# A change to a kernel

A Trainium2 kernel in raw Bass. Each change is traced through the code before it is run; then its result is given, and at the end why.

## The inputs

From the reference program:

~~~python
kernel_name = 'mk_gnn_resnorm_d2_gnn_r32_5ffcd7'
_drawn_inputs = setup_inputs
def setup_inputs(seed: int=0):
    np.random.seed(seed)
    _w = jnp.asarray
    def _rec_inputs():
        import jax
        import jax.numpy as jnp
        _gk = jax.random.key(seed)
        x = -0.000202 + 1 * jax.random.normal(jax.random.fold_in(_gk, 1), (3125, 128), jnp.float32)
        _s = jax.random.randint(jax.random.fold_in(_gk, 2), (50000,), 0, 3125, jnp.int32)
        _d = jax.random.randint(jax.random.fold_in(_gk, 3), (50000,), 0, 3125, jnp.int32)
        _loop = jnp.arange(3125, dtype=jnp.int32)
        src = jnp.concatenate([_s, _d, _loop])
        dst = jnp.concatenate([_d, _s, _loop])
        _o = jnp.argsort(dst, stable=True)
        src = src[_o]
        dst = dst[_o]
        return (x, src, dst)
    x, src, dst = _rec_inputs()
    def _L0_gnn_setup():
        import jax, jax.numpy as jnp
        import numpy as np
        K = 3
        ALPHA = 0.5
        key = jax.random.key(seed)
        k1, k2, k3, k4 = jax.random.split(key, 4)
        N, E, D_IN, D_OUT = (50000, 20000, 128, 128)
        h = jax.random.normal(k1, (N, D_IN), dtype=jnp.float32)
        W = jax.random.normal(k2, (D_OUT, D_IN), dtype=jnp.float32) * (1.0 / np.sqrt(D_IN))
        src = jax.random.randint(k3, (E,), 0, N, dtype=jnp.int64)
        dst = jax.random.randint(k4, (E,), 0, N, dtype=jnp.int64)
        return {'h': h, 'W': W, 'src': src, 'dst': dst}
    _L0_gnn_all = _L0_gnn_setup()
    _L0_gnn_in = {k: v for k, v in _L0_gnn_all.items() if k in ('W',)}
    del _L0_gnn_all
    def _L1_gnn_setup():
        import jax, jax.numpy as jnp
        import numpy as np
        N_NODES = 50000
        N_EDGES = 25000
        H = 128
        LN_EPS = 1e-05
        key = jax.random.key(seed)
        ks = jax.random.split(key, 8)
        x = jax.random.normal(ks[0], (N_NODES, H), dtype=jnp.float32)
        edge_index = jax.random.randint(ks[1], (2, N_EDGES), 0, N_NODES, dtype=jnp.int64)
        W1 = jax.random.normal(ks[2], (2 * H, H), dtype=jnp.float32) * 0.02
        b1 = jnp.zeros((H,), dtype=jnp.float32)
        W2 = jax.random.normal(ks[3], (H, 1), dtype=jnp.float32) * 0.02
        b2 = jnp.zeros((1,), dtype=jnp.float32)
        gamma = jnp.ones((H,), dtype=jnp.float32)
        beta = jnp.zeros((H,), dtype=jnp.float32)
        return {'x': x, 'edge_index': edge_index, 'W1': W1, 'b1': b1, 'W2': W2, 'b2': b2, 'gamma': gamma, 'beta': beta}
    _L1_gnn_all = _L1_gnn_setup()
    _L1_gnn_in = {k: v for k, v in _L1_gnn_all.items() if k in ('W1', 'b1', 'W2', 'b2', 'gamma', 'beta')}
    del _L1_gnn_all
    return {'x': x, 'src': src, 'dst': dst, 'L0_gnn_W': _L0_gnn_in['W'], 'L1_gnn_W1': _L1_gnn_in['W1'], 'L1_gnn_b1': _L1_gnn_in['b1'], 'L1_gnn_W2': _L1_gnn_in['W2'], 'L1_gnn_b2': _L1_gnn_in['b2'], 'L1_gnn_gamma': _L1_gnn_in['gamma'], 'L1_gnn_beta': _L1_gnn_in['beta']}
def setup_inputs(seed=0):
    import zlib
    import numpy as np
    out = dict(_drawn_inputs(seed))
    spreads = {'L1_gnn_b1': (0.0, 0.8), 'L1_gnn_gamma': (1.0, 0.2), 'L1_gnn_beta': (0.0, 0.1)}
    factors = {'L1_gnn_W1': 5.882, 'L1_gnn_W2': 5.657}
    for name, (base, spread) in spreads.items():
        noise = np.random.default_rng([zlib.crc32(name.encode()), seed]).standard_normal(out[name].shape)
        drawn = base * np.exp(spread * noise) if base else spread * noise
        out[name] = jnp.asarray(drawn.astype(out[name].dtype))
    for name, factor in factors.items():
        out[name] = (out[name] * factor).astype(out[name].dtype)
    return out
~~~

## The kernel

This version passes the check below. Parts that the changes do not touch are left out, as marked.

~~~python
import concourse.bass as bass
from concourse import mybir
from contextlib import ExitStack
def gnn_kernel(nc, x, src, dst, w0, w1, b1, w2, b2, gamma, beta, out):
    f32, i32 = mybir.dt.float32, mybir.dt.int32
    f16, f8 = mybir.dt.float16, mybir.dt.float8e4
    ALU, ACT = mybir.AluOpType, mybir.ActivationFunctionType
    ET = mybir.EngineType
    P = 128
    N, D = x.shape
    E = src.shape[0]
    NB = -(-N // P)
    NPAD = NB * P
    JW = 20
    CODES = NB * JW
    TPB = 4
    BPS = 4
    TPS = TPB * BPS
    BE = TPB * P
    SB = -(-E // (TPS * P))
    T = SB * TPS
    NBAT = SB * BPS
    TILES = -(-E // P)
    BATCHES = -(-TILES // TPB)
    TB = -(-T // P)
    QR = P // BPS
    LN_EPS = 1e-5
    USCALE = 32.0
    NM = 8
    GROUP = 5
    assert D == P and CODES <= 512 and NB % 2 == 1 and SB % 2 == 1 and N + QR <= NPAD and SB >= 5
    MAKER = "GGAGDGAGDGAGDGAG"
    assert len(MAKER) == TPS
    def tiles_in(n):
        return min(TPS, TILES - n * TPS) if isinstance(n, int) else TPS
    def tiles_of(b):
        return min(TPB, TILES - b * TPB) if isinstance(b, int) else TPB
    def batches_in(n):
        return min(BPS, BATCHES - n * BPS) if isinstance(n, int) else BPS
    def made(n, i):
        return n * MAKER.count(MAKER[i]) + MAKER[:i + 1].count(MAKER[i])
    ctx = ExitStack()
    with ctx:
        def sb(name, shape, dt):
            return ctx.enter_context(nc.sbuf_tensor(name, shape, dt))
        def sem(name):
            return ctx.enter_context(nc.semaphore(name))
        bank = [ctx.enter_context(nc.psum_tensor(f"bank{i}", [P, 512], f32)) for i in range(8)]
        src_table = nc.dram_tensor("src_table", (NPAD, 2 * D), f32, kind="Internal").ap()
        tgt_table = nc.dram_tensor("tgt_table", (NPAD, D), f32, kind="Internal").ap()
        xs = sb("xs", [P, NB, D], f32)
        hx_words = sb("hx", [P, max(NB * D, 3 * TB * P)], f32)
        hx = hx_words[:, 0:NB * D].rearrange("p (b k) -> p b k", k=D)
        ys_words = sb("ys", [P, max(NB * D, 2 * TB * P)], f32)
        ys = ys_words[:, 0:NB * D].rearrange("p (b k) -> p b k", k=D)
        UW = 2 * D + 2
        u0_words, u1_words = (sb(f"U{k}", [P, max(NB * UW // 2, 2 * TB * P)], f32) for k in range(2))
        U = [u[:, 0:NB * UW // 2].bitcast(f16).rearrange("p (b k) -> p b k", k=UW)
             for u in (u0_words, u1_words)]
        u8 = mybir.dt.uint8
        region = sb("region", [P, max(NB * NPAD // 4, 2 * TPS * 2 * D + 8192)], f32)
        count = region[:, 0:NB * NPAD // 4].bitcast(f8).rearrange("p (h d) -> p h d", h=NB)
        count_bytes = region[:, 0:NB * NPAD // 4].bitcast(u8).rearrange("p (h d) -> p h d", h=NB)
        LEFT = range((TILES - TPB) // TPB, BATCHES)
        def carve(block, taken, sizes, dt=f32):
            words = 1
            for n in sizes:
                words *= n
            view = block[:, taken[0]:taken[0] + words]
            taken[0] += words
            view = view.bitcast(dt) if dt != f32 else view
            if len(sizes) == 1:
                return view
            if len(sizes) == 2:
                return view.rearrange("p (a b) -> p a b", b=sizes[1])
            return view.rearrange("p (a b c) -> p a b c", b=sizes[1], c=sizes[2])
        taken = [0]
        G = carve(region, taken, [2 * TPS, 2 * D])
        dstb = [carve(region, taken, [BE], i32) for _ in range(2)]
        ohT = [carve(region, taken, [BE]) for _ in range(2)]
        qwin = [carve(region, taken, [D]) for _ in range(2)]
        ohJ = [carve(region, taken, [TPS, JW]) for _ in range(2)]
        S = [carve(region, taken, [TPB, D]) for _ in range(2)]
        fa = carve(region, taken, [GROUP, D])
        fb = carve(region, taken, [GROUP, D])
        res = [carve(region, taken, [GROUP, D]) for _ in range(2)]
        aggT = sb("aggT", [P, max(NPAD, 3 * TB * P)], f32)
        rows = carve(ys_words, [0], [2, TB, P], i32)
        ints = carve(u1_words, [0], [2, TB * P], i32)
        rowf = carve(hx_words, [0], [3, TB * P])
        colf = carve(aggT, [0], [3, TB * P])
        meta = sb("meta", [P, SB, 3, TPS], f32)
        CODE, LOW, HIGH = range(3)
        jT = sb("jT", [P, T], f32)
        idxf = sb("idxf", [P, T], f32)
        idx = sb("idx", [P, T], i32)
        basebc = sb("basebc", [P, NBAT], f32)
        base = [sb(f"base{k}", [1, NBAT + 4], i32) for k in range(3)]
        rowid = sb("rowid", [P, SB], f32)
        shared_at = sb("shared_at", [1, NBAT + 4], i32)
        shared_is = sb("shared_is", [P, NBAT + 1], f32)
        step_f = sb("step_f", [P, NBAT], f32)
        column = sb("column", [P, NB, 1], f32)
        now = sb("now", [P, 3, TPS], f32)
        now_g = sb("now_g", [P, TPS], f32)
        now_a = sb("now_a", [P, TPS], f32)
        away = [sb(f"away{i}", [P, P], f16) for i in range(2)]
        one = sb("one", [P, 1], f32)
        iota = sb("iota", [P, 512], f16)
        ident = sb("ident", [P, P], f32)
        ones = sb("ones", [1, P], f32)
        place = sb("place", [P, 1], f32)
        eps = sb("eps", [P, 1], f32)
        w0s = sb("w0s", [P, D], f32)
        w0T = sb("w0T", [P, D], f32)
        w1s = sb("w1s", [P, 2, D], f32)
        vec = sb("vec", [P, 4, D], f32)
        B1, W2, GAMMA, BETA = range(4)
        b2s = sb("b2s", [P, 1], f32)
        M = [sb(f"M{i}", [P, CODES], f16) for i in range(NM)]
        L = [sb(f"L{i}", [P, P], f16) for i in range(NM)]
        H = [sb(f"H{i}", [P, NM, NB], f16) for i in range(TPS // NM)]
        stage = [sb(f"stage{i}", [P, NB, JW], f8) for i in range(2)]
        deg = sb("deg", [P, NB], f32)
        rt = sb("rt", [P, NB], f32)
        nout = sb("nout", [P, NB], f32)
        su = sb("su", [P, NB], f32)
# ... lines 128 to 165 left out
        now_ready = sem("now_ready")
        code_ready = sem("code_ready")
        low_ready = {maker: sem(f"low_ready_{maker}") for maker in "DGA"}
        now_g_ready = sem("now_g_ready")
        now_a_ready = sem("now_a_ready")
        away_ready = sem("away_ready")
        hi_ready = sem("hi_ready")
        tile_done = sem("tile_done")
        carried = sem("carried")
# ... lines 175 to 218 left out
        block = ctx.enter_context(nc.Block())
        def chained(eng, name, before, length):
            done = [0]
            def link(ins=None):
                if ins is None:
                    assert done[0] == length, (name, done[0])
                    return
                done[0] += 1
                ins.then_inc(chain[name], 1)
                eng.wait_ge(chain[name], before + done[0])
            return link
        def load_four(engine, table, n, most):
            _, vals = nc.values_load_multi_w_load_instructions(
                table[0:1, bass.ds(n * BPS, BPS)], engines=[engine], min_val=0, max_val=most,
                skip_runtime_bounds_check_because="targets lie in 0..N-1, padding is N, places are clamped")
            return vals
        def in_pairs(eng, body, first, end, peeled=1):
            for n in range(first, first + peeled):
                body(n, n % 2)
            if end - first > peeled:
                with eng.Fori(first + peeled, end - 1, 2) as i:
                    body(i, 1)
                    body(i + 1, 0)
        def hold(eng, n):
            if not is_static(n):
                eng.nop(nofuse=True)
        def blk(a, b):
            return a[:, bass.ds(b, 1), :].rearrange("p o k -> p (o k)")
        def is_static(n):
            return isinstance(n, int)
        HALVES = [(0, min(4, TB))] + ([(4, TB)] if TB > 4 else [])
        GROUPS = [(g, min(g + GROUP, NB)) for g in range(0, NB, GROUP)]
        def stores(p, end):
            return 16 * sum((min(e, N // P) > a) + (min(e, N // P) < e)
                            for g, (a, e) in enumerate(GROUPS[:end]) if g % 2 == p)
        @block.sync
        def _(sp):
# ... lines 256 to 258 left out
            for a, ap in enumerate((src, dst)):
# ... lines 260 to 265 left out
                if E % P:
                    sp.dma_start(rows[full:full + 1, a, whole, 0:E % P],
                                 ap[at + full * P:E].rearrange("(p i) -> p i", p=1)).then_inc(idx_loaded, 16)
            whole = N // P
            sp.wait_ge(pads_set, 3)
# ... lines 271 to 280 left out
            def tables(b, p):
                sp.wait_ge(y_ready, b + 1)
                hold(sp, b)
                sp.dma_start(src_table[bass.ds(b * P, P), D:2 * D], yb[p][:, :]).then_inc(y_tabled[p], 16)
                sp.wait_ge(p_ready, b + 1)
                hold(sp, b)
                sp.dma_start(src_table[bass.ds(b * P, P), 0:D], Ps[p][:, :]).then_inc(p_tabled[p], 16)
                sp.wait_ge(q_ready, b + 1)
                hold(sp, b)
                sp.dma_start(tgt_table[bass.ds(b * P, P), :], Qs[p][:, :]).then_inc(q_tabled[p], 16)
            in_pairs(sp, tables, 0, NB)
            for p in range(2):
                sp.wait_ge(q_tabled[p], 16 * ((NB + 1 - p) // 2))
            def window(n, p):
# ... lines 295 to 303 left out
                for q in range(batches_in(n)):
                    at = n * (BPS * BE) + q * BE
                    size = min(E - at, BE) if is_static(n) else BE
                    if size > 0:
                        sp.dma_start(dstb[p][q * QR:(q + 1) * QR, 0:size],
                                     dst[bass.ds(at, size)].rearrange("(o e) -> o e", o=1)
                                     .broadcast_to([QR, size])).then_inc(win_loaded[p], 16)
            in_pairs(sp, window, 0, SB - 2, 3)
            window(SB - 2, 1)
# ... lines 313 to 322 left out
            for p in range(min(2, len(GROUPS))):
                sp.wait_ge(stored[p], stores(p, len(GROUPS)))
        @block.gpsimd
        def _(g):
            nc.gpsimd.memset(rows[:, 0, E // (P * P):TB, :], NPAD).then_inc(pads_set, 1)
            nc.gpsimd.memset(rows[:, 1, E // (P * P):TB, :], N).then_inc(pads_set, 1)
            nc.gpsimd.memset(xs[:, NB - 1, :], 0.0).then_inc(pads_set, 1)
            nc.gpsimd.memset(ident[:, :], 0.0).then_inc(ident_zero, 1)
            nc.gpsimd.iota(iota[:, :], pattern=[[1, 512]], base=0, channel_multiplier=0,
                           allow_small_or_imprecise_dtypes=True)
            nc.gpsimd.memset(ones[:, :], 1.0)
            nc.gpsimd.memset(eps[:, :], LN_EPS)
            nc.gpsimd.memset(one[:, :], 1.0)
            nc.gpsimd.iota(place[:, :], pattern=[[0, 1]], base=0, channel_multiplier=1,
                           allow_small_or_imprecise_dtypes=True)
            nc.gpsimd.memset(U[0][:, :, 2 * D:2 * D + 2], 1.0)
            g.wait_ge(ident_zero, 1)
            nc.gpsimd.affine_select(out=ident[:, :], in_=ident[:, :], compare_op=ALU.not_equal, fill=1.0,
                                    base=0, pattern=[[-1, P]], channel_multiplier=1).then_inc(consts_set, 1)
            nc.gpsimd.memset(region[:, 0:NB * NPAD // 4], 0.0).then_inc(count_zeroed, 1)
            g.wait_ge(base_ready, 1)
            def lows(n, p):
                if not (is_static(n) and n == 0):
                    g.wait_ge(low_ready["G"], n * MAKER.count("G"))
                nc.gpsimd.tensor_copy(now_g[:, :], meta[:, bass.ds(n, 1), LOW, :].rearrange(
                    "p o t -> p (o t)")).then_inc(now_g_ready, 1)
                g.wait_ge(now_g_ready, n + 1)
                for i in range(tiles_in(n)):
                    if MAKER[i] == "G":
                        t = n * TPS + i
                        if not (is_static(n) and t < NM):
                            g.wait_ge(tile_done, t - NM + 1)
                            hold(g, n)
                        nc.gpsimd.tensor_scalar(L[i % NM][:, :], iota[:, 0:P], now_g[:, i:i + 1], None,
                                                ALU.is_equal).then_inc(low_ready["G"], 1)
            in_pairs(g, lows, 0, SB - 2)
            lows(SB - 2, 1)
            lows(SB - 1, 0)
            nc.gpsimd.memset(aggT[:, 0:NPAD], 0.0).then_inc(sums_zeroed, 1)
            def keep_y(b, p):
                g.wait_ge(y_ready, b + 1)
                nc.gpsimd.tensor_copy(blk(ys, b), yb[p][:, :]).then_inc(y_kept, 1)
            in_pairs(g, keep_y, 0, NB)
            for p in range(2):
                g.wait_ge(p_tabled[p], 16 * ((NB + 1 - p) // 2))
                g.wait_ge(y_tabled[p], 16 * ((NB + 1 - p) // 2))
            def gather(n, p):
                if not (is_static(n) and n < 2):
                    for q in range(BPS):
                        g.wait_ge(gathered[p * BPS + q], 32 * (n - p))
                nc.gpsimd.tensor_copy(inow[p][:, :], idx[:, bass.ds(n * TPS, TPS)]).then_inc(inow_ready, 1)
                g.wait_ge(inow_ready, n + 1)
                for i in range(tiles_in(n)):
# ... lines 376 to 389 left out
        def _(dve):
# ... lines 391 to 397 left out
            nc.vector.tensor_copy(rowf[:, 0:2, :], ints[:, :, :]).then_inc(rowf_ready, 1)
            dve.wait_ge(colf_ready, 3 * len(HALVES))
            for k in range(3):
                nc.vector.memset(base[k][0:1, 0:4], 0)
# ... lines 402 to 411 left out
            link(nc.vector.tensor_tensor(
                jT[:, :].rearrange("p (b t) -> p b t", t=TPB),
                colf[:, 2, 0:T].rearrange("p (b t) -> p b t", t=TPB),
                basebc[:, :].unsqueeze(2).broadcast_to([P, NBAT, TPB]), ALU.subtract))
            col = colf[:, :, 0:T].rearrange("p a (s t) -> p a s t", t=TPS)
            nc.vector.scalar_tensor_tensor(
                out=meta[:, :, 0, :], in0=col[:, 0], scalar=float(JW),
                in1=jT[:, :].rearrange("p (s t) -> p s t", t=TPS), op0=ALU.mult, op1=ALU.add)
            nc.vector.tensor_copy(meta[:, :, LOW, :], col[:, 1])
            nc.vector.tensor_copy(meta[:, :, HIGH, :], col[:, 0])
            link(nc.vector.scalar_tensor_tensor(out=idxf[:, :], in0=colf[:, 0, 0:T], scalar=float(P),
                                                in1=colf[:, 1, 0:T], op0=ALU.mult, op1=ALU.add))
            nc.vector.tensor_scalar_min(idx[:, :], idxf[:, :], float(NPAD - 1)).then_inc(base_ready, 1)
            dve.wait_ge(base_ready, 1)
            dve.wait_ge(consts_set, 1)
            def carry(b, at, q):
                dve.wait_ge(tile_done, min((b + 1) * TPB, TILES) if is_static(b) else (b + 1) * TPB)
                dve.wait_ge(staged, b)
                own, before = (bank[k % BPS][:, 0:CODES].rearrange("p (h j) -> p h j", j=JW)
                               for k in (q, q - 1))
                nc.vector.tensor_scalar(column[:, :, :], before[:, :, bass.ds(at, 1)],
                                        shared_is[:, bass.ds(b, 1)], None, ALU.mult).then_inc(column_read, 1)
                dve.wait_ge(column_read, b)
                nc.vector.tensor_tensor(own[:, :, 0:1], own[:, :, 0:1], column[:, :, :], ALU.add)\
                  .then_inc(carried, 1)
            def onehots(n, p):
                if not (is_static(n) and n == 0):
                    dve.wait_ge(code_ready, n * TPS)
                    dve.wait_ge(low_ready["D"], n * MAKER.count("D"))
                nc.vector.tensor_copy(now[:, :, :], meta[:, bass.ds(n, 1), :, :].rearrange(
                    "p o a t -> p (o a) t")).then_inc(now_ready, 1)
                at = load_four(ET.DVE, shared_at, n, JW - 1)
                dve.wait_ge(now_ready, n + 1)
                for i in range(tiles_in(n)):
                    t = n * TPS + i
                    if i % NM == 0:
                        if not (is_static(n) and n == 0):
                            dve.wait_ge(tile_done, t - TPS + NM)
                        nc.vector.tensor_tensor(
                            H[i // NM][:, :, :], iota[:, 0:NB].unsqueeze(1).broadcast_to([P, NM, NB]),
                            now[:, HIGH, i:i + NM].unsqueeze(2).broadcast_to([P, NM, NB]),
                            ALU.is_equal).then_inc(hi_ready, 1)
                    if not (is_static(n) and t < NM):
                        dve.wait_ge(tile_done, t - NM + 1)
                    nc.vector.tensor_scalar(M[i % NM][:, :], iota[:, 0:CODES], now[:, CODE, i:i + 1], None,
                                            ALU.is_equal).then_inc(code_ready, 1)
                    if MAKER[i] == "D":
                        nc.vector.tensor_scalar(L[i % NM][:, :], iota[:, 0:P], now[:, LOW, i:i + 1], None,
                                                ALU.is_equal).then_inc(low_ready["D"], 1)
                    if i % TPB == 2 and not (is_static(n) and t < 2 * TPB):
                        q = i // TPB
                        carry(n * BPS + q - 1, at[q], (q - 1) % BPS)
            in_pairs(dve, onehots, 0, SB - 2)
            onehots(SB - 2, 1)
            onehots(SB - 1, 0)
            for b in range((TILES - 3) // TPB, BATCHES):
                carry(b, dve.value_load(shared_at[0:1, b + 1:b + 2], min_val=0, max_val=JW - 1), b % BPS)
            dve.wait_ge(tile_done, TILES)
            nc.vector.tensor_scalar_max(deg[:, :], bank[4][:, 0:NB], 1.0).then_inc(outdeg_ready, 1)
            dve.wait_ge(outroot_ready, 1)
            link(nc.vector.reciprocal(nout[:, :], rt[:, :]))
            nc.vector.tensor_scalar(su[:, :], nout[:, :], USCALE, None, ALU.mult)
            link(nc.vector.tensor_scalar(sh[:, :], nout[:, :], 0.5 * USCALE, None, ALU.mult))
            dve.wait_ge(x_loaded, 32)
            def start(b, p):
                link = chained(dve, "start", b * 1, 1)
                nc.vector.tensor_scalar(blk(hx, b), blk(xs, b), sh[:, bass.ds(b, 1)], None, ALU.mult)
                link(nc.vector.tensor_scalar(blk(U[0], b)[:, 0:D], blk(xs, b), su[:, bass.ds(b, 1)], None,
                                             ALU.mult))
                nc.vector.scalar_tensor_tensor(out=blk(U[0], b)[:, D:2 * D], in0=blk(xs, b),
                                               scalar=su[:, bass.ds(b, 1)], in1=blk(U[0], b)[:, 0:D],
                                               op0=ALU.mult, op1=ALU.subtract).then_inc(u_ready, 1)
            in_pairs(dve, start, 0, NB)
            def scaled_sums(k, b, p, factor, plus, link):
                ps = bank[2 * (k % 2) + p]
                link(nc.vector.scalar_tensor_tensor(
                    out=t1[p][:, :], in0=ps[:, D:2 * D], scalar=factor, in1=plus, op0=ALU.mult, op1=ALU.add))
                nc.vector.scalar_tensor_tensor(
                    out=t2[p][:, :], in0=ps[:, 0:D], scalar=factor, in1=t1[p][:, :], op0=ALU.mult,
                    op1=ALU.add).then_inc(hop_drained, 1)
                dve.wait_ge(hop_drained, k * NB + b + 1)
            def split(k, b, p, link):
                u = blk(U[(k + 1) % 2], b)
                link(nc.vector.tensor_copy(u[:, 0:D], t2[p][:, :]))
                nc.vector.tensor_tensor(u[:, D:2 * D], t2[p][:, :], u[:, 0:D], ALU.subtract)\
                  .then_inc(u_ready, 1)
# ... lines 498 to 511 left out
            def hop1(b, p):
                link = chained(dve, "hop1", b * 2, 2)
                dve.wait_ge(hop_psum, NB + b + 1)
                scaled_sums(1, b, p, c1[:, bass.ds(b, 1)], blk(hx, b), link)
                split(1, b, p, link)
                link()
# ... lines 518 to 546 left out
            def scores(n, p, q):
# ... lines 548 to 551 left out
                nc.vector.tensor_tensor(
                    S[q % 2][:, 0:m, :], bank[q % 2][:, 0:m * P].rearrange("p (t k) -> p t k", t=m),
                    G[:, p * TPS + q * TPB:p * TPS + q * TPB + m, 0:D], ALU.add).then_inc(s_done, 1)
                dve.wait_ge(s_done, b + 1)
                for i in range(m):
# ... lines 557 to 561 left out
            def weigh(n, p, q):
                b = n * BPS + q
                m = tiles_of(b)
                dve.wait_ge(w_ready, b + 1)
                if not (is_static(b) and b < 2):
                    dve.wait_ge(agg_psum, b - 1)
                nc.vector.tensor_tensor(
                    ohW[q % 2][:, 0:m, :], ohJ[p][:, q * TPB:q * TPB + m, :],
                    ws[q % 2][:, 0:m].unsqueeze(2).broadcast_to([P, m, JW]), ALU.mult).then_inc(ohw_ready, 1)
            def add_sums(b, q, first_target):
                dve.wait_ge(agg_psum, b + 1)
                if is_static(b) and b == 0:
                    dve.wait_ge(sums_zeroed, 1)
                else:
                    dve.wait_ge(agg_added, b)
                at = aggT[:, bass.ds(first_target, JW)]
                nc.vector.tensor_tensor(at, bank[2 + q % 2][:, 0:JW], at, ALU.add).then_inc(agg_added, 1)
            def attend(n, p):
                begin = is_static(n) and n == 0
# ... lines 581 to 584 left out
                nc.vector.tensor_scalar(ohT[p][:, :], dstb[p][:, :], rowid[:, bass.ds(n, 1)], None,
                                        ALU.is_equal).then_inc(ohT_ready, 1)
                if not begin:
                    dve.wait_ge(ohw_ready, n * BPS - 1)
# ... lines 589 to 606 left out
            def last(ins):
                done[0] += 1
                ins.then_inc(chain["last"], 1)
                return done[0]
# ... lines 611 to 652 left out
        def _(pe):
# ... lines 654 to 661 left out
            pe.wait_ge(w_loaded, 16 * 7)
            nc.tensor.transpose(bank[7][:, 0:P], w0s[:, :], ident[:, :]).then_inc(w0T_psum, 1)
            pe.wait_ge(colf_ready, 3 * len(HALVES))
            nc.tensor.matmul(bank[6][:, 0:NBAT], ones[:, :], colf[0:1, 2, 0:T:TPB], start=True, stop=True)\
              .then_inc(base_psum, 1)
            def counts(n, p):
                begin = is_static(n) and n == 0
                for i in range(tiles_in(n)):
                    t, q = n * TPS + i, i // TPB
                    end = is_static(n) and t == TILES - 1
                    if i % NM == 0:
                        pe.wait_ge(hi_ready, n * (TPS // NM) + i // NM + 1)
                    if i % TPB == 0 and not begin:
                        pe.wait_ge(staged, n * BPS + q - BPS + 1)
                        pe.wait_ge(carried, n * BPS + q - BPS + 1)
                    pe.wait_ge(code_ready, t + 1)
                    pe.wait_ge(low_ready[MAKER[i]], made(n, i))
                    nc.tensor.matmul(bank[q][:, 0:CODES], L[i % NM][:, :], M[i % NM][:, :],
                                     start=i % TPB == 0, stop=i % TPB == TPB - 1 or end)
                    nc.tensor.matmul(bank[4][:, 0:NB], L[i % NM][:, :], H[i // NM][:, i % NM, :],
                                     start=begin and i == 0, stop=end).then_inc(tile_done, 1)
            in_pairs(pe, counts, 0, SB - 2)
            counts(SB - 2, 1)
            counts(SB - 1, 0)
            def node_step(step, b, p):
                if step == 0:
                    pe.wait_ge(hop_drained, 2 * NB + b + 1)
                    nc.tensor.transpose(bank[4][:, 0:P], t2[p][:, :], ident[:, :]).then_inc(x3T_psum, 1)
                elif step == 1:
                    pe.wait_ge(x3T_ready, b + 1)
                    nc.tensor.matmul(bank[5][:, 0:D], x3T[:, :], w0T[:, :], start=True, stop=True)\
                      .then_inc(v_psum, 1)
                elif step == 2:
                    pe.wait_ge(y_ready, b + 1)
                    nc.tensor.transpose(bank[7][:, 0:P], yb[p][:, :], ident[:, :]).then_inc(yT_psum, 1)
                else:
                    pe.wait_ge(yT_ready, b + 1)
# ... lines 699 to 727 left out
            def target_part(n, p, q):
                b = n * BPS + q
                if q == 0:
                    pe.wait_ge(ohT_ready, n + 1)
                if not (is_static(b) and b < 2):
                    pe.wait_ge(s_done, b - 1)
                for i in range(tiles_of(b)):
                    z = nc.tensor.matmul(bank[q % 2][:, i * P:(i + 1) * P],
                                         ohT[p][q * QR:(q + 1) * QR, i * P:(i + 1) * P],
                                         qwin[p][q * QR:(q + 1) * QR, :], start=True, stop=True)
                z.then_inc(s_psum, 1)
            def sums(n, p, q):
                b = n * BPS + q
                m = tiles_of(b)
                pe.wait_ge(ohw_ready, b + 1)
                if not (is_static(b) and b < 2):
                    pe.wait_ge(agg_added, b - 1)
                for i in range(m):
                    z = nc.tensor.matmul(bank[2 + q % 2][:, 0:JW], G[:, p * TPS + q * TPB + i, D:2 * D],
                                         ohW[q % 2][:, i, :], start=i == 0, stop=i == m - 1)
                z.then_inc(agg_psum, 1)
            def attend(n, p):
                for q in range(batches_in(n)):
                    target_part(n, p, q)
                    if not (is_static(n) and n == 0 and q < 2):
                        sums(*((n, p, q - 2) if q >= 2 else (n - 1, 1 - p, q + BPS - 2)))
# ... lines 754 to 766 left out
        def _(act):
            for a in range(3):
                for h, (k0, k1) in enumerate(HALVES):
                    act.wait_ge(colf_psum, a * len(HALVES) + h + 1)
                    nc.scalar.copy(colf[:, a, k0 * P:k1 * P], bank[2 * a + h][:, 0:(k1 - k0) * P])\
                      .then_inc(colf_ready, 1)
            act.wait_ge(base_psum, 1)
            nc.scalar.copy(basebc[:, :], bank[6][:, 0:NBAT]).then_inc(base_copied, 1)
            act.wait_ge(w0T_psum, 1)
            nc.scalar.mul(w0T[:, :], bank[7][:, 0:D], 0.5)
            act.wait_ge(base_ready, 1)
            act.wait_ge(consts_set, 1)
            def place(b, q, to):
                if is_static(b) and b == 0:
                    act.wait_ge(tile_done, TPB)
                    act.wait_ge(count_zeroed, 1)
                else:
                    act.wait_ge(carried, b)
                    act.wait_ge(count_copied, b)
                hold(act, b)
                nc.scalar.activation(stage[q % 2][:, :, :],
                                     bank[q][:, 0:CODES].rearrange("p (h j) -> p h j", j=JW),
                                     ACT.Copy, saturate=True).then_inc(staged, 1)
                act.wait_ge(staged, b + 1)
                nc.scalar.copy(count_bytes[:, :, bass.ds(to, JW)], stage[q % 2][:, :, :].bitcast(u8))\
                  .then_inc(count_copied, 1)
            def lows_and_counts(n, p):
                if not (is_static(n) and n == 0):
                    act.wait_ge(away_ready, n * MAKER.count("A"))
                nc.scalar.copy(now_a[:, :], meta[:, bass.ds(n, 1), LOW, :].rearrange("p o t -> p (o t)"))\
                  .then_inc(now_a_ready, 1)
                first = load_four(ET.Activation, base[1], n, N)
                act.wait_ge(now_a_ready, n + 1)
                for i in range(tiles_in(n)):
                    t = n * TPS + i
                    if MAKER[i] == "A":
                        k = made(n, i)
                        d = away[MAKER[:i].count("A") % 2]
                        nc.scalar.activation(d[:, :], iota[:, 0:P], ACT.Square, bias=now_a[:, i:i + 1],
                                             scale=-1.0)\
                          .then_inc(away_ready, 1)
                        act.wait_ge(away_ready, k)
                        if not (is_static(n) and t < NM):
                            act.wait_ge(tile_done, t - NM + 1)
                        nc.scalar.activation(L[i % NM][:, :], d[:, :], ACT.Relu, bias=one[:, 0:1], scale=-1.0)\
                          .then_inc(low_ready["A"], 1)
                    if i % TPB == 3 and not (is_static(n) and t < TPB):
                        place(n * BPS + i // TPB - 1, (i // TPB - 1) % BPS, first[i // TPB])
            in_pairs(act, lows_and_counts, 0, SB - 2)
            lows_and_counts(SB - 2, 1)
            lows_and_counts(SB - 1, 0)
            for b in LEFT:
                place(b, b % BPS, act.value_load(base[1][0:1, b + 1:b + 2], min_val=0, max_val=N))
            act.wait_ge(outdeg_ready, 1)
            nc.scalar.sqrt(rt[:, :], deg[:, :]).then_inc(outroot_ready, 1)
            def in_root(b, p):
                act.wait_ge(indeg_ready, b + 1)
                nc.scalar.sqrt(irt[:, bass.ds(b, 1)], indeg[:, bass.ds(b, 1)]).then_inc(inroot_ready, 1)
            in_pairs(act, in_root, 0, NB)
            def node(b, p):
                act.wait_ge(x3T_psum, b + 1)
                nc.scalar.copy(x3T[:, :], bank[4][:, 0:P]).then_inc(x3T_ready, 1)
                act.wait_ge(var_ready, b + 1)
                nc.scalar.activation(mv[:, 2:3], mv[:, 1:2], ACT.Sqrt, bias=eps[:, 0:1]).then_inc(dev_ready, 1)
                act.wait_ge(yT_psum, b + 1)
                nc.scalar.copy(yT[:, :], bank[7][:, 0:P]).then_inc(yT_ready, 1)
                act.wait_ge(pq_psum, b + 1)
                if not (is_static(b) and b < 2):
                    act.wait_ge(p_tabled[p], 8 * (b - p))
                nc.scalar.copy(Ps[p][:, :], bank[6][:, 0:D]).then_inc(p_ready, 1)
            in_pairs(act, node, 0, NB, 3)
            def sigmoids(n, p):
                for q in range(batches_in(n)):
                    b = n * BPS + q
                    m = tiles_of(b)
                    act.wait_ge(z_ready, b + 1)
                    if not (is_static(b) and b < 2):
                        act.wait_ge(ohw_ready, b - 1)
                    nc.scalar.activation(ws[q % 2][:, 0:m], zs[q % 2][:, 0:m], ACT.Sigmoid, bias=b2s[:, 0:1])\
                      .then_inc(w_ready, 1)
# ... lines 847 to 849 left out
            for g, (b0, b_end) in enumerate(GROUPS):
                for rnd in range(2):
                    act.wait_ge(fvar_ready, 2 * g + rnd + 1)
                    nc.scalar.activation(fsd[:, 0:b_end - b0], fmv[:, 0:b_end - b0, 1], ACT.Sqrt,
                                         bias=eps[:, 0:1]).then_inc(fdev_ready, 1)
_INS = ["x", "src", "dst", "L0_gnn_W", "L1_gnn_W1", "L1_gnn_b1", "L1_gnn_W2", "L1_gnn_b2",
        "L1_gnn_gamma", "L1_gnn_beta"]
def kernel(**inputs):
# ... lines 858 to 863 left out
    for name in _INS:
        a = _np.ascontiguousarray(inputs[name])
        arrays[f"in_{name}_dram"] = a
        args.append(nc.dram_tensor(f"in_{name}_dram", a.shape, _mybir.dt.from_np(a.dtype), kind="ExternalInput").ap())
    shape = inputs["x"].shape
    args.append(nc.dram_tensor("out_0_dram", shape, _mybir.dt.float32, kind="ExternalOutput").ap())
# ... lines 870 to 873 left out
~~~

## The check

Each version is built for the chip and then run in the instruction-level simulator with its race detector on. The run must end, and the outputs must be finite and agree with the reference within bounds. A version can fail by a data race, a semaphore race, a deadlock, NaN or inf, wrong values, a read of memory that it has not written, or a refusal by the build. The simulator fills memory that was never written with NaN and refuses most reads of bytes that still belong to an earlier tile.

## Change 1, to the kernel above

~~~diff
--- before.py
+++ after.py
@@ -30,7 +30,8 @@
     GROUP = 5
     assert D == P and CODES <= 512 and NB % 2 == 1 and SB % 2 == 1 and N + QR <= NPAD and SB >= 5
     MAKER = "GGAGDGAGDGAGDGAG"
-    assert len(MAKER) == TPS
+    PAIRS = ((2, 6), (10, 14))
+    assert len(MAKER) == TPS and all(MAKER[i] == "A" for pair in PAIRS for i in pair)
     def tiles_in(n):
         return min(TPS, TILES - n * TPS) if isinstance(n, int) else TPS
     def tiles_of(b):
@@ -38,6 +39,8 @@
     def batches_in(n):
         return min(BPS, BATCHES - n * BPS) if isinstance(n, int) else BPS
     def made(n, i):
+        if MAKER[i] == "A":
+            return n * len(PAIRS) + [i in pair for pair in PAIRS].index(True) + 1
         return n * MAKER.count(MAKER[i]) + MAKER[:i + 1].count(MAKER[i])
     ctx = ExitStack()
     with ctx:
@@ -54,7 +57,7 @@
         ys_words = sb("ys", [P, max(NB * D, 2 * TB * P)], f32)
         ys = ys_words[:, 0:NB * D].rearrange("p (b k) -> p b k", k=D)
         UW = 2 * D + 2
-        u0_words, u1_words = (sb(f"U{k}", [P, max(NB * UW // 2, 2 * TB * P)], f32) for k in range(2))
+        u0_words, u1_words = (sb(f"U{k}", [P, max(NB * UW // 2, 2 * TB * P + T)], f32) for k in range(2))
         U = [u[:, 0:NB * UW // 2].bitcast(f16).rearrange("p (b k) -> p b k", k=UW)
              for u in (u0_words, u1_words)]
         u8 = mybir.dt.uint8
@@ -87,12 +90,12 @@
         aggT = sb("aggT", [P, max(NPAD, 3 * TB * P)], f32)
         rows = carve(ys_words, [0], [2, TB, P], i32)
         ints = carve(u1_words, [0], [2, TB * P], i32)
+        idxf = carve(u1_words, [2 * TB * P], [T])
         rowf = carve(hx_words, [0], [3, TB * P])
         colf = carve(aggT, [0], [3, TB * P])
         meta = sb("meta", [P, SB, 3, TPS], f32)
         CODE, LOW, HIGH = range(3)
         jT = sb("jT", [P, T], f32)
-        idxf = sb("idxf", [P, T], f32)
         idx = sb("idx", [P, T], i32)
         basebc = sb("basebc", [P, NBAT], f32)
         base = [sb(f"base{k}", [1, NBAT + 4], i32) for k in range(3)]
@@ -101,10 +104,10 @@
         shared_is = sb("shared_is", [P, NBAT + 1], f32)
         step_f = sb("step_f", [P, NBAT], f32)
         column = sb("column", [P, NB, 1], f32)
-        now = sb("now", [P, 3, TPS], f32)
-        now_g = sb("now_g", [P, TPS], f32)
-        now_a = sb("now_a", [P, TPS], f32)
-        away = [sb(f"away{i}", [P, P], f16) for i in range(2)]
+        now = [sb(f"now{i}", [P, 3, TPS], f32) for i in range(2)]
+        now_g = [sb(f"now_g{i}", [P, TPS], f32) for i in range(2)]
+        now_a = [sb(f"now_a{i}", [P, TPS], f32) for i in range(2)]
+        away = sb("away", [P, 2, P], f16)
         one = sb("one", [P, 1], f32)
         iota = sb("iota", [P, 512], f16)
         ident = sb("ident", [P, P], f32)
@@ -118,7 +121,7 @@
         B1, W2, GAMMA, BETA = range(4)
         b2s = sb("b2s", [P, 1], f32)
         M = [sb(f"M{i}", [P, CODES], f16) for i in range(NM)]
-        L = [sb(f"L{i}", [P, P], f16) for i in range(NM)]
+        L = sb("L", [P, TPS, P], f16)
         H = [sb(f"H{i}", [P, NM, NB], f16) for i in range(TPS // NM)]
         stage = [sb(f"stage{i}", [P, NB, JW], f8) for i in range(2)]
         deg = sb("deg", [P, NB], f32)
@@ -341,20 +344,23 @@
                                     base=0, pattern=[[-1, P]], channel_multiplier=1).then_inc(consts_set, 1)
             nc.gpsimd.memset(region[:, 0:NB * NPAD // 4], 0.0).then_inc(count_zeroed, 1)
             g.wait_ge(base_ready, 1)
+            def take(n, p):
+                nc.gpsimd.tensor_copy(now_g[p][:, :], meta[:, bass.ds(n, 1), LOW, :].rearrange(
+                    "p o t -> p (o t)")).then_inc(now_g_ready, 1)
+            take(0, 0)
             def lows(n, p):
-                if not (is_static(n) and n == 0):
-                    g.wait_ge(low_ready["G"], n * MAKER.count("G"))
-                nc.gpsimd.tensor_copy(now_g[:, :], meta[:, bass.ds(n, 1), LOW, :].rearrange(
-                    "p o t -> p (o t)")).then_inc(now_g_ready, 1)
                 g.wait_ge(now_g_ready, n + 1)
-                for i in range(tiles_in(n)):
-                    if MAKER[i] == "G":
-                        t = n * TPS + i
-                        if not (is_static(n) and t < NM):
-                            g.wait_ge(tile_done, t - NM + 1)
-                            hold(g, n)
-                        nc.gpsimd.tensor_scalar(L[i % NM][:, :], iota[:, 0:P], now_g[:, i:i + 1], None,
-                                                ALU.is_equal).then_inc(low_ready["G"], 1)
+                mine = [i for i in range(tiles_in(n)) if MAKER[i] == "G"]
+                for i in mine:
+                    if not (is_static(n) and n == 0):
+                        g.wait_ge(tile_done, n * TPS + i - TPS + 1)
+                        hold(g, n)
+                    nc.gpsimd.tensor_scalar(L[:, i, :], iota[:, 0:P], now_g[p][:, i:i + 1], None,
+                                            ALU.is_equal).then_inc(low_ready["G"], 1)
+                    if i == mine[len(mine) // 2] and not (is_static(n) and n == SB - 1):
+                        if not (is_static(n) and n == 0):
+                            g.wait_ge(low_ready["G"], n * MAKER.count("G"))
+                        take(n + 1, 1 - p)
             in_pairs(g, lows, 0, SB - 2)
             lows(SB - 2, 1)
             lows(SB - 1, 0)
@@ -424,22 +430,21 @@
             nc.vector.tensor_scalar_min(idx[:, :], idxf[:, :], float(NPAD - 1)).then_inc(base_ready, 1)
             dve.wait_ge(base_ready, 1)
             dve.wait_ge(consts_set, 1)
-            def carry(b, at, q):
-                dve.wait_ge(tile_done, min((b + 1) * TPB, TILES) if is_static(b) else (b + 1) * TPB)
+            def read_shared(b, at, q):
                 dve.wait_ge(staged, b)
-                own, before = (bank[k % BPS][:, 0:CODES].rearrange("p (h j) -> p h j", j=JW)
-                               for k in (q, q - 1))
+                before = bank[(q - 1) % BPS][:, 0:CODES].rearrange("p (h j) -> p h j", j=JW)
                 nc.vector.tensor_scalar(column[:, :, :], before[:, :, bass.ds(at, 1)],
                                         shared_is[:, bass.ds(b, 1)], None, ALU.mult).then_inc(column_read, 1)
+            def add_shared(b, q):
+                dve.wait_ge(tile_done, min((b + 1) * TPB, TILES) if is_static(b) else (b + 1) * TPB)
                 dve.wait_ge(column_read, b)
-                nc.vector.tensor_tensor(own[:, :, 0:1], own[:, :, 0:1], column[:, :, :], ALU.add)\
-                  .then_inc(carried, 1)
+                own = bank[q][:, 0:CODES].rearrange("p (h j) -> p h j", j=JW)[:, :, 0:1]
+                nc.vector.tensor_tensor(own, own, column[:, :, :], ALU.add).then_inc(carried, 1)
+            def take(n, p):
+                nc.vector.tensor_copy(now[p][:, :, :], meta[:, bass.ds(n, 1), :, :].rearrange(
+                    "p o a t -> p (o a) t")).then_inc(now_ready, 1)
+            take(0, 0)
             def onehots(n, p):
-                if not (is_static(n) and n == 0):
-                    dve.wait_ge(code_ready, n * TPS)
-                    dve.wait_ge(low_ready["D"], n * MAKER.count("D"))
-                nc.vector.tensor_copy(now[:, :, :], meta[:, bass.ds(n, 1), :, :].rearrange(
-                    "p o a t -> p (o a) t")).then_inc(now_ready, 1)
                 at = load_four(ET.DVE, shared_at, n, JW - 1)
                 dve.wait_ge(now_ready, n + 1)
                 for i in range(tiles_in(n)):
@@ -449,23 +454,32 @@
                             dve.wait_ge(tile_done, t - TPS + NM)
                         nc.vector.tensor_tensor(
                             H[i // NM][:, :, :], iota[:, 0:NB].unsqueeze(1).broadcast_to([P, NM, NB]),
-                            now[:, HIGH, i:i + NM].unsqueeze(2).broadcast_to([P, NM, NB]),
+                            now[p][:, HIGH, i:i + NM].unsqueeze(2).broadcast_to([P, NM, NB]),
                             ALU.is_equal).then_inc(hi_ready, 1)
                     if not (is_static(n) and t < NM):
                         dve.wait_ge(tile_done, t - NM + 1)
-                    nc.vector.tensor_scalar(M[i % NM][:, :], iota[:, 0:CODES], now[:, CODE, i:i + 1], None,
+                    nc.vector.tensor_scalar(M[i % NM][:, :], iota[:, 0:CODES], now[p][:, CODE, i:i + 1], None,
                                             ALU.is_equal).then_inc(code_ready, 1)
                     if MAKER[i] == "D":
-                        nc.vector.tensor_scalar(L[i % NM][:, :], iota[:, 0:P], now[:, LOW, i:i + 1], None,
+                        nc.vector.tensor_scalar(L[:, i, :], iota[:, 0:P], now[p][:, LOW, i:i + 1], None,
                                                 ALU.is_equal).then_inc(low_ready["D"], 1)
+                    if i % TPB == 1 and i + 1 < tiles_in(n) and not (is_static(n) and t < TPB):
+                        read_shared(n * BPS + i // TPB - 1, at[i // TPB], (i // TPB - 1) % BPS)
                     if i % TPB == 2 and not (is_static(n) and t < 2 * TPB):
-                        q = i // TPB
-                        carry(n * BPS + q - 1, at[q], (q - 1) % BPS)
+                        add_shared(n * BPS + i // TPB - 1, (i // TPB - 1) % BPS)
+                    if i == TPS // 2 + 1 or (i == tiles_in(n) - 1 and i < TPS // 2 + 1):
+                        if is_static(n) and n == SB - 1:
+                            continue
+                        if not (is_static(n) and n == 0):
+                            dve.wait_ge(code_ready, n * TPS)
+                            dve.wait_ge(low_ready["D"], n * MAKER.count("D"))
+                        take(n + 1, 1 - p)
             in_pairs(dve, onehots, 0, SB - 2)
             onehots(SB - 2, 1)
             onehots(SB - 1, 0)
             for b in range((TILES - 3) // TPB, BATCHES):
-                carry(b, dve.value_load(shared_at[0:1, b + 1:b + 2], min_val=0, max_val=JW - 1), b % BPS)
+                read_shared(b, dve.value_load(shared_at[0:1, b + 1:b + 2], min_val=0, max_val=JW - 1), b % BPS)
+                add_shared(b, b % BPS)
             dve.wait_ge(tile_done, TILES)
             nc.vector.tensor_scalar_max(deg[:, :], bank[4][:, 0:NB], 1.0).then_inc(outdeg_ready, 1)
             dve.wait_ge(outroot_ready, 1)
@@ -676,9 +690,9 @@
                         pe.wait_ge(carried, n * BPS + q - BPS + 1)
                     pe.wait_ge(code_ready, t + 1)
                     pe.wait_ge(low_ready[MAKER[i]], made(n, i))
-                    nc.tensor.matmul(bank[q][:, 0:CODES], L[i % NM][:, :], M[i % NM][:, :],
+                    nc.tensor.matmul(bank[q][:, 0:CODES], L[:, i, :], M[i % NM][:, :],
                                      start=i % TPB == 0, stop=i % TPB == TPB - 1 or end)
-                    nc.tensor.matmul(bank[4][:, 0:NB], L[i % NM][:, :], H[i // NM][:, i % NM, :],
+                    nc.tensor.matmul(bank[4][:, 0:NB], L[:, i, :], H[i // NM][:, i % NM, :],
                                      start=begin and i == 0, stop=end).then_inc(tile_done, 1)
             in_pairs(pe, counts, 0, SB - 2)
             counts(SB - 2, 1)
@@ -790,28 +804,39 @@
                 act.wait_ge(staged, b + 1)
                 nc.scalar.copy(count_bytes[:, :, bass.ds(to, JW)], stage[q % 2][:, :, :].bitcast(u8))\
                   .then_inc(count_copied, 1)
+            def take(n, p):
+                nc.scalar.copy(now_a[p][:, :], meta[:, bass.ds(n, 1), LOW, :].rearrange("p o t -> p (o t)"))\
+                  .then_inc(now_a_ready, 1)
+            take(0, 0)
+            def lows(n, p, k):
+                pair = [i for i in PAIRS[k] if i < tiles_in(n)]
+                if not pair:
+                    return
+                before = n * len(PAIRS) + k
+                if not (is_static(before) and before == 0):
+                    act.wait_ge(low_ready["A"], before)
+                for m, i in enumerate(pair):
+                    nc.scalar.activation(away[:, m, :], iota[:, 0:P], ACT.Square, bias=now_a[p][:, i:i + 1],
+                                         scale=-1.0).then_inc(away_ready, 1)
+                act.wait_ge(away_ready, 2 * before + len(pair))
+                if not (is_static(n) and n == 0):
+                    act.wait_ge(tile_done, n * TPS + pair[-1] - TPS + 1)
+                step = PAIRS[k][1] - PAIRS[k][0]
+                nc.scalar.activation(L[:, pair[0]:pair[-1] + 1:step, :], away[:, 0:len(pair), :], ACT.Relu,
+                                     bias=one[:, 0:1], scale=-1.0).then_inc(low_ready["A"], 1)
             def lows_and_counts(n, p):
-                if not (is_static(n) and n == 0):
-                    act.wait_ge(away_ready, n * MAKER.count("A"))
-                nc.scalar.copy(now_a[:, :], meta[:, bass.ds(n, 1), LOW, :].rearrange("p o t -> p (o t)"))\
-                  .then_inc(now_a_ready, 1)
                 first = load_four(ET.Activation, base[1], n, N)
                 act.wait_ge(now_a_ready, n + 1)
-                for i in range(tiles_in(n)):
-                    t = n * TPS + i
-                    if MAKER[i] == "A":
-                        k = made(n, i)
-                        d = away[MAKER[:i].count("A") % 2]
-                        nc.scalar.activation(d[:, :], iota[:, 0:P], ACT.Square, bias=now_a[:, i:i + 1],
-                                             scale=-1.0)\
-                          .then_inc(away_ready, 1)
-                        act.wait_ge(away_ready, k)
-                        if not (is_static(n) and t < NM):
-                            act.wait_ge(tile_done, t - NM + 1)
-                        nc.scalar.activation(L[i % NM][:, :], d[:, :], ACT.Relu, bias=one[:, 0:1], scale=-1.0)\
-                          .then_inc(low_ready["A"], 1)
-                    if i % TPB == 3 and not (is_static(n) and t < TPB):
-                        place(n * BPS + i // TPB - 1, (i // TPB - 1) % BPS, first[i // TPB])
+                lows(n, p, 0)
+                for q in range(tiles_in(n) // TPB):
+                    if not (is_static(n) and n == 0 and q == 0):
+                        place(n * BPS + q - 1, (q - 1) % BPS, first[q])
+                    if q == 0:
+                        lows(n, p, 1)
+                        if not (is_static(n) and n == SB - 1):
+                            if not (is_static(n) and n == 0):
+                                act.wait_ge(away_ready, n * 2 * len(PAIRS))
+                            take(n + 1, 1 - p)
             in_pairs(act, lows_and_counts, 0, SB - 2)
             lows_and_counts(SB - 2, 1)
             lows_and_counts(SB - 1, 0)
~~~

### Trace

1. The diff, hunk by hunk.
 - PAIRS and the assert are added; `made` changes for A tiles.
 - `idxf` moves into `u1_words` after `ints`; U1's size term gains T.
 - `now`, `now_g` and `now_a` are doubled; `away` becomes [P,2,P].
 - L becomes [P,TPS,P], one slot per tile of a step.
 - GpSimd: `take` and a new `lows`; semaphores `now_g_ready`, `low_ready["G"]`, `tile_done`.
 - DVE: `carry` is split into `read_shared` and `add_shared`; `column`, `column_read`, `carried`, banks 0-3. `take` is placed mid-step.
 - DVE leftovers call both halves.
 - PE reads `L[:, i, :]`.
 - ACT: paired `lows`, `take`, and the `place` loop over q.

2. Constants. N=3125, so NB=25, NPAD=3200, CODES=500. E=50000+50000+3125=103125, so TILES=806, SB=51, T=816, NBAT=204, BATCHES=202, TB=7. The last step n=50 has 6 tiles (800..805). HALVES is (0,4),(4,7).

3. MAKER is G G A G D G A G D G A G D G A G. A sits at 2, 6, 10, 14, so the assert holds. `made` for A gives 2n+1 for tiles 2 and 6, and 2n+2 for 10 and 14. ACT increments `low_ready["A"]` once per pair, so the counts agree. At n=50 `lows(…,1)` has an empty pair and returns; `lows(…,0)` has tile 2 alone, since 6 < 6 is false, and PE needs 101 = 2*50+1. These agree.

4. Does `idxf` in U1 overlap anything live? `ints` takes words 0..1791 and `idxf` 1792..2607. U1 holds max(25*258/2=3225, 2608)=3225 words, so it fits. `idxf` is read by the min into `idx`, which increments `base_ready`; DVE waits for that before going on, and U[1] is filled only in the hops. No conflict. Space: `idxf` frees 3264 bytes per partition, L grows by 2048, and the doubled `now` tensors add 192+64+64, so the total shrinks.

5. L slots. GpSimd waits `tile_done >= 16n+i-15` for n>0, which is the tile of the same slot in the step before. ACT waits on `pair[-1]`, the later slot, and PE runs tiles in order. DVE's D tiles wait t-7, which is stronger. At n=0 nothing has been read from L, so the missing wait is harmless.

6. ACT's paired Relu: out is `L[:, 2:7:6, :]`, two slots of 128; in is `away[:, 0:2, :]`. Shapes match, with 16-bit SBUF operands. At n=50 the output is `L[:, 2:3:6, :]` with `away[:, 0:1, :]`. Reuse of `away` waits for `low_ready["A"] >= before`, the previous Relu. `away_ready` reaches 2*before+2 per pair, and 2*100+1 at n=50. The dependency is covered.

7. Could the pairs deadlock? At step n, ACT makes the second pair after `place(4n-1)`, which needs `carried >= 4n-1`. DVE adds that at i=2, after tile 4n*4 is finished, which precedes this step's tile 2. DVE's M at i=2 needs tile_done 16n-5. PE tile 10 comes later than both. `place(4n)` at q=1 needs carry 4n, at DVE i=6, with batch 4n (tiles 0..3) done; those use the first pair, already made. No cycle is visible.

8. The `take` copies. `now[1-p]` is written at step n, i=9, after `code_ready >= 16n`, all M reads of step n-1. H reads of step n-1 in `now` precede M increments on the in-order DVE. The next step waits `now_ready >= n+2`. The GpSimd and ACT copies likewise wait for the previous step's readers. At n=50 no `take(51)` occurs. Closed.

9. Now the split carry. In the old code the condition was `i % TPB == 2` and not `t < 2*TPB`: at n=0 the first call is i=10, with carry(1). Batch 0 has no carry, and `column_read` stood at b after the read for b. The new guard on the read is `not (is_static(n) and t < TPB)`, while the add keeps `t < 2 * TPB`. Does the read fire for batch 0?
 - n=0, i=1: t=1 < 4, skipped.
 - n=0, i=5: t=5, not below 4, and 6 < 16. `read_shared(0*4+1-1, at[1], 0)` runs, with b=0.
 - n=0, i=6: t=6 < 8, so no add follows.
 - n=0, i=9: `read_shared(1, …)`; i=10: `add_shared(1, 1)`.
 So there is one read too many.

10. What does `read_shared(0)` read? `before = bank[(0 - 1) % 4]` is bank[3]; the columns are at, 20+at, …, 480+at. The wait is `staged >= 0`, always true. Who has written bank 3? Batch 3 is tiles 12..15, and PE needs `code_ready >= 13`, whose M is issued on DVE only after this read. The setup used `bank[2 * a + h]`: bank 3 is a=1, h=1, and ACT takes `0:(k1-k0)*P` = 0:384 from it. Lines 654 to 661 that fill it are left out, but the printed read uses 384 columns only. Columns 400+at through 480+at, for h=20..24, lie beyond that, and no printed line writes them before. The VectorE operand therefore contains never-written PSUM, filled with NaN, and the product goes to `column`.

11. Does the NaN reach a result? `read_shared(1)` overwrites `column` before the first add, so the NaN is unlikely to reach an output; the read itself happens on every schedule.

12. The second effect: `column_read` is now one ahead. Before `add_shared(1)` the reads for 0 and 1 give 2, but the wait is `column_read >= 1`, met by the read for 0. The same lag holds for a middle b=100 (101 increments, wait 100) and for the leftovers 200 and 201, where the add stands directly behind its read. The Trainium skill's VectorE page says that the drain does not make a same-engine read-after-write safe without a semaphore. The `tile_done` waits do not cover the read of `column`. This is an unordered read-after-write on `column`.

13. The last step otherwise: n=50, i=1 reads for 199, i=2 adds 199; i=5 has 6 < 6 false, so no read. The leftover range is 200..201 with a read and an add each. ACT: `6 // 4 = 1`, place(199), then LEFT 200 and 201. The sequence is complete.

14. Weighing. Both faults come from the guard `t < TPB` on the read. First met is the read of bank 3 at n=0, i=5, which takes in columns that nothing has written; the read-after-write race on `column` comes from i=10 on. If the simulator lets the NaN operand pass, the race detector should report the race on `column`. The forecast is a failure by the unwritten read, with the race as the nearest alternative.

Verdict before the run: it reads memory that it has not written, or goes out of bounds (chance of passing: 4 in 100).

### Result

The version read memory that it had not written, or went out of bounds.

~~~text
RuntimeError: Attempt to read data for psum tensor bank3 (id: 4) accessed memory that's partially uninitialized
~~~

## Trying a fix

Steps 9 and 10 hold: `bank3` in the message is `bank[(0 - 1) % BPS]`, read by `read_shared(0, ...)` at n=0, i=5, where the guard stops only t below 4. The repair must start reads at batch 1, which also removes the surplus `column_read` count of step 12.

~~~diff
--- before.py
+++ after.py
@@ -464,5 +464,5 @@
                         nc.vector.tensor_scalar(L[:, i, :], iota[:, 0:P], now[p][:, LOW, i:i + 1], None,
                                                 ALU.is_equal).then_inc(low_ready["D"], 1)
-                    if i % TPB == 1 and i + 1 < tiles_in(n) and not (is_static(n) and t < TPB):
+                    if i % TPB == 1 and i + 1 < tiles_in(n) and not (is_static(n) and t < 2 * TPB):
                         read_shared(n * BPS + i // TPB - 1, at[i // TPB], (i // TPB - 1) % BPS)
                     if i % TPB == 2 and not (is_static(n) and t < 2 * TPB):
~~~

The first read becomes b=1 at n=0, i=9, from bank 0, after `staged >= 1`. Each read b then brings `column_read` to b, as `add_shared` expects, up to the leftovers 200 and 201. The earlier read still waits for `staged >= b`, which follows the add for b-1, so reuse of `column` stays ordered. No space changes. The remaining risk is a hidden fault in the paired ACT writes or in the `idxf` overlay, and none shows in the printed counts. Chance of passing: 88 in 100.

The patched version passed the check.

The run confirms that reads starting at batch 1 cure the fault; it adds no wait and gives up no part of the change, since batch 0 never needed a read. The paired ACT writes and the `idxf` overlay passed in the same run, as far as this check sees (the patched version was not run on a chip). The `column_read` half was not tested alone.

## Why change 1 failed

The rule that an operand be written before it is read comes from the checker's message; before the change one guard, `t < 2 * TPB`, covered read and add. On a chip what this read puts in `column` is overwritten before the first add. For batches 200 and 201, where the add directly follows its read and the count is one ahead, a stale `column` is possible (not run).

The trace in hindsight. The forecast was right. Steps 9 and 10 decided it, and they hold. Step 10 leaned on left-out lines for what setup writes to the bank; the message settles that doubt.

Step 6 misreads a slice. The code has `step = PAIRS[k][1] - PAIRS[k][0]`, which is 4, so the output is `L[:, 2:7:4, :]`, slots 2 and 6; a step of 6 would give slot 2 alone. At n=50 it is `L[:, 2:3:4, :]`. In step 7, the add for batch 4n-1 waits for `tile_done >= 16n`, met by tile 16n-1, not by tile 16n. Neither slip changes the verdict.

Step 12 is right on the counts, but it leaves out what the Trainium skill's VectorE page adds: one intervening DVE op removes the stale read. In the loop the M of `i % TPB == 2` stands between read and add, so the chip hazard falls on batches 200 and 201. No run shows this second fault by itself. The patched version does not have it, since its count of reads equals the batch number again.

To carry over. When one guarded step is split into a read half and an add half, run both guards for the first trips: an extra first read can touch an unwritten bank and also leave the semaphore that orders the add one count ahead.
